# A change to a kernel

A Trainium2 kernel in Tile for eight cores. Each change is traced through the code before it is run; then its result is given, and at the end why.

## The inputs

From the reference program:

~~~python
kernel_name = 'mk_audio_tower_d1_tok_audfeat512_r4_32d3b5'
~~~

The reference program's inputs, by name, type and shape, before any split over the cores:

~~~text
x: bfloat16 [128, 256, 128]
L0_tok_W: bfloat16 [1, 128]
L0_tok_b: bfloat16 [1]
L0_attn_W_Q: bfloat16 [128, 128]
L0_attn_W_K: bfloat16 [128, 128]
L0_attn_W_V: bfloat16 [128, 128]
L0_attn_W_G: bfloat16 [128, 128]
L0_attn_W_O: bfloat16 [128, 128]
L0_attn_gn_weight: bfloat16 [128]
L0_attn_gn_bias: bfloat16 [128]
L0_ffn_Wg: bfloat16 [128, 8]
L0_ffn_W1: bfloat16 [8, 128, 512]
L0_ffn_b1: bfloat16 [8, 512]
L0_ffn_W2: bfloat16 [8, 512, 128]
L0_ffn_b2: bfloat16 [8, 128]
L0_ffn_ln_g: bfloat16 [128]
L0_ffn_ln_b: bfloat16 [128]
L0_ffn_out_g: bfloat16 [128]
L0_ffn_out_b: bfloat16 [128]
~~~

## The kernel

This version passes the check below.

~~~python
import heapq
import numpy as np
import ml_dtypes
from concourse import mybir
BF = mybir.dt.bfloat16
F32 = mybir.dt.float32
U32 = mybir.dt.uint32
I32 = mybir.dt.int32
ACT = mybir.ActivationFunctionType
OP = mybir.AluOpType
EPS = 1e-5
G = 2
NB = 16
NBG = NB // G
TG = 512 // G
TI = TG // 128
NBLK = 2 * NBG
PREP = 0.9
LEAD = 5
def input_shard_spec():
    return {"x": (("core_a", "core_b", "hbm"), None, None)}
class Plan:
    def __init__(self):
        self.free = {}
        self.now = 0.0
        self.lag = 0.0
        self.local = {}
        self.heap = []
        self.count = 0
    def op(self, eng, dur):
        nominal = self.local.get(eng, self.now)
        start = max(nominal, self.free.get(eng, 0.0))
        self.local[eng] = nominal + dur
        self.free[eng] = start + dur
        if eng != "P":
            self.lag = max(self.lag, start - nominal)
    def launch(self, t, gen, bias=0.0):
        heapq.heappush(self.heap, (t + bias, self.count, t, bias, gen))
        self.count += 1
    def run(self):
        while self.heap:
            _, k, t, bias, gen = heapq.heappop(self.heap)
            self.now, self.lag, self.local = t, 0.0, {}
            try:
                t = t + next(gen)
            except StopIteration:
                continue
            t += self.lag
            heapq.heappush(self.heap, (t + bias, k, t, bias, gen))
class Engine:
    def __init__(self, eng, key, plan):
        self.eng, self.key, self.plan = eng, key, plan
    def __getattr__(self, name):
        fn = getattr(self.eng, name)
        def call(*args, **kw):
            out = kw["out"] if "out" in kw else args[0]
            n = int(np.prod(out.shape[1:]))
            if self.key == "T":
                dur = 0.005 if "tile_position" in kw and out.shape[0] == 32 else 0.0007 * n + 0.01
            elif self.key == "S":
                dur = 0.055 + 0.00083 * n
            elif self.key == "V":
                dur = 0.066 + 0.00105 * n
            else:
                dur = 0.66 if kw.get("op") == OP.pow else 0.4
            self.plan.op(self.key, dur)
            return fn(*args, **kw)
        return call
def _consts():
    p = np.arange(128)
    ident = np.eye(128, dtype=np.float32)
    g16 = np.where((p[:, None] // 16) == np.arange(8)[None, :], 1.0 / 16, 0.0)
    gam = 1.0 - np.exp2(-5.0 - np.arange(8))
    t = np.arange(32)
    d = t[None, :] - t[:, None]
    decay = np.stack([np.where(d >= 0, np.exp(d * np.log(gm)), 0.0) * 0.25 for gm in gam], axis=1)
    decay = np.tile(decay.reshape(32, 256), (4, 1))
    dmask = np.zeros((128, NBLK), np.float32)
    rowoff = np.zeros((128, 1), np.float32)
    for i in range(NBLK):
        r = 32 * (i % 4) + i // 4
        dmask[r, i] = 1.0
        rowoff[r] = 128.0 * (i % 2)
    c1 = np.concatenate([ident, dmask, g16], axis=1).astype(ml_dtypes.bfloat16)
    bmask = ((p[:, None] // 32) % 2 == np.arange(2)[None, :]).astype(np.float32)
    iot = np.stack([2.0 * p, 2.0 * p + 1], axis=1)
    e8 = np.tile(np.arange(8)[None, :], (128, 1))
    cf = np.concatenate([iot, rowoff, np.full((128, 1), EPS), e8, np.full((128, 16), -0.5),
                         np.full((128, 4), 0.5), bmask], axis=1).astype(np.float32)
    return c1, cf, decay.astype(np.float32)
def kernel(tc, ins, outs):
    nc = tc.nc
    Y = nc.sync
    plan = Plan()
    V, S, P, T = nc.vector, nc.scalar, nc.gpsimd, nc.tensor
    x, out = ins["x"], outs[0]
    c1n, cfn, dcn = _consts()
    c1d = nc.inline_tensor(c1n, name="c1d")
    dcd = nc.inline_tensor(dcn, name="dcd")
    cfd = nc.inline_tensor(cfn, name="cfd")
    with tc.sbuf_pool(name="w", bufs=1) as wp, tc.sbuf_pool(name="s", bufs=1) as sp, \
            tc.psum_pool(name="ps", bufs=1) as pp:
        turn = [0, 0]
        def bank(k, shape, dt, name):
            return pp.tile(shape, dt, name=name, offset=2048 * k)
        def single(g, shape, dt, name):
            turn[g] += 1
            return bank(2 * g + turn[g] % 2, shape, dt, name)
        def double(k, shape, dt, name):
            return bank(4 + 2 * (k % 2), shape, dt, name)
        xs = wp.tile([128, NB, 2, 128], BF, name="xs")
        c1 = wp.tile([128, c1n.shape[1]], BF, name="c1")
        decay = wp.tile([128, 8, 32], F32, name="decay")
        cf = wp.tile([128, cfn.shape[1]], F32, name="cf")
        wz = wp.tile([128, 63], BF, name="wz")
        onesb = wp.tile([128, 128], BF, name="onesb")
        wkqg = wp.tile([128, 5, 128], BF, name="wkqg")
        wvi = wp.tile([128, 2, 128], BF, name="wvi")
        vz = [wp.tile([128, TI, 2, 4, 64], BF, name=f"vz{g}") for g in range(G)]
        onesrow = wp.tile([1, 512], BF, name="onesrow")
        o128 = wp.tile([1, 128], BF, name="o128")
        V.memset(onesb[:], 1.0)
        V.memset(wz[:], 0.0)
        V.memset(wkqg[:, 0:4, :], 0.0)
        for g in range(G):
            V.memset(vz[g][:], 0.0)
        V.memset(onesrow[:], 1.0)
        V.memset(o128[:], 1.0 / 128)
        vec = wp.tile([128, 4], BF, name="vec")
        col = lambda n: ins[n].rearrange("(d o) -> d o", o=1)
        wqkvg = wp.tile([128, 4, 128], BF, name="wqkvg")
        w1 = wp.tile([128, 8, 512], BF, name="w1")
        b1 = wp.tile([1, 4096], BF, name="b1")
        gnb = wp.tile([1, 128], BF, name="gnb")
        wg = wp.tile([128, 8], BF, name="wg")
        b2 = wp.tile([8, 128], BF, name="b2")
        wo0 = wp.tile([128, 128], BF, name="wo0")
        ogb = wp.tile([128, 2, 128], BF, name="ogb")
        w2 = wp.tile([128, 8, 4, 128], BF, name="w2")
        def load_x(q):
            Y.dma_start(out=xs[:, 4 * q:4 * q + 4, :, :].rearrange("p b r d -> p b (r d)"),
                        in_=x[4 * q:4 * q + 4].rearrange("b (p r) d -> p b (r d)", r=2))
        def load_w1(q):
            Y.dma_start(out=w1[:, 2 * q:2 * q + 2, :], in_=ins["L0_ffn_W1"][2 * q:2 * q + 2].rearrange("e d h -> d e h"))
        def load_w(eng, i):
            eng.dma_start(out=wqkvg[:, i, :], in_=ins["L0_attn_W_" + "KQVG"[i]][:, :])
        S.dma_start(out=c1[:], in_=c1d[:, :])
        load_x(0)
        load_x(1)
        S.dma_start(out=wz[:, 31:32], in_=ins["L0_tok_W"].rearrange("o d -> d o"))
        P.dma_start(out=vec[:, 0:1], in_=col("L0_ffn_ln_g"))
        load_w(Y, 2)
        S.dma_start(out=cf[:], in_=cfd[:, :])
        S.preload_act_table(ACT.Gelu_apprx_tanh)
        P.dma_start(out=vec[:, 1:2], in_=col("L0_ffn_ln_b"))
        load_w(Y, 1)
        load_w(P, 0)
        load_w1(0)
        P.dma_start(out=b1[:], in_=ins["L0_ffn_b1"].rearrange("(o e) h -> o (e h)", o=1))
        load_w1(1)
        load_w(P, 3)
        load_x(2)
        P.dma_start(out=vec[:, 2:3], in_=col("L0_attn_gn_weight"))
        load_x(3)
        P.dma_start(out=decay[:].rearrange("p h t -> p (h t)"), in_=dcd[:, :])
        Y.dma_start(out=wo0[:], in_=ins["L0_attn_W_O"][:, :])
        P.dma_start(out=gnb[:], in_=ins["L0_attn_gn_bias"].rearrange("(o d) -> o d", o=1))
        load_w1(2)
        load_w1(3)
        Y.dma_start(out=wg[:], in_=ins["L0_ffn_Wg"][:, :])
        Y.dma_start(out=b2[:], in_=ins["L0_ffn_b2"][:, :])
        Y.dma_start(out=ogb[:, 0, :], in_=ins["L0_ffn_out_g"].rearrange("(o d) -> o d", o=1).broadcast_to([128, 128]))
        Y.dma_start(out=ogb[:, 1, :], in_=ins["L0_ffn_out_b"].rearrange("(o d) -> o d", o=1).broadcast_to([128, 128]))
        for q in range(2):
            Y.dma_start(out=w2[:, 4 * q:4 * q + 4].rearrange("p e c d -> p e (c d)"),
                        in_=ins["L0_ffn_W2"][4 * q:4 * q + 4].rearrange("e (p c) d -> p e (c d)", c=4))
        identb, dmask, g16 = c1[:, 0:128], c1[:, 128:128 + NBLK], c1[:, 128 + NBLK:136 + NBLK]
        iot, rowoff, epsc, e8, mh, ph, bmask = (cf[:, 0:2], cf[:, 2:3], cf[:, 3:4], cf[:, 4:12], cf[:, 12:28], cf[:, 28:32],
                                                cf[:, 32:34])
        identf = wp.tile([128, 128], F32, name="identf")
        jcb = wp.tile([128, 128], BF, name="jcb")
        vecf = wp.tile([128, 4], F32, name="vecf")
        mm = wp.tile([128, 128], BF, name="mm")
        lnb128 = wp.tile([128, 1], F32, name="lnb128")
        wgf = wp.tile([128, 8], F32, name="wgf")
        wo = wp.tile([128, 128], BF, name="wo")
        w1p = wp.tile([128, 8, 512], BF, name="w1p")
        lng, lnb, gnw = (vecf[:, i:i + 1] for i in range(3))
        st = [dict() for _ in range(G)]
        def prep_a():
            V.tensor_scalar(out=jcb[:], in0=identb, scalar1=-1.0 / 128, scalar2=None, op0=OP.add)
            P.tensor_copy(out=wvi[:, 1, :], in_=identb)
            P.tensor_copy(out=identf[:], in_=identb)
            yield 2.4
            V.tensor_copy(out=vecf[:, 0:2], in_=vec[:, 0:2])
            V.tensor_scalar(out=lnb128[:], in0=lnb, scalar1=1.0 / 128, scalar2=None, op0=OP.mult)
            V.tensor_scalar(out=mm[:], in0=jcb[:], scalar1=lng, scalar2=lnb128[:], op0=OP.mult, op1=OP.add)
            yield 5.0
            P.tensor_copy(out=vecf[:, 2:3], in_=vec[:, 2:3])
            P.tensor_scalar(out=wo[:], in0=wo0[:], scalar1=0.5, scalar2=None, op0=OP.mult)
            yield 5.0
            P.tensor_copy(out=wgf[:], in_=wg[:])
        def centre():
            ps = bank(2, [128, 3, 128], F32, "wps")
            T.matmul(ps[:].rearrange("p a b -> p (a b)"), lhsT=jcb[:], rhs=wqkvg[:, 0:3].rearrange("p a b -> p (a b)"), start=True, stop=True)
            yield 0.6
            vs = wp.tile([128, 8], F32, name="vs")
            vc = wp.tile([128, 128], F32, name="vc")
            S.copy(out=vc[:], in_=ps[:, 2, :])
            yield 0.35
            V.tensor_reduce(out=vs[:], in_=vc[:].rearrange("p (h k) -> p h k", k=16), axis=mybir.AxisListType.X, op=OP.add)
            pr2 = lambda a: a.rearrange("p (g r k) -> p g r k", r=2, k=32)
            for r in range(2):
                S.copy(out=pr2(wkqg[:, 2 + r, :])[:, :, r, :], in_=pr2(ps[:, 1, :])[:, :, r, :])
            pr = lambda a: a.rearrange("p (h e k) -> p h e k", e=2, k=16)
            for e in range(2):
                S.copy(out=pr(wkqg[:, e, :])[:, :, e, :], in_=pr(ps[:, 0, :])[:, :, e, :])
            yield 0.35
            V.scalar_tensor_tensor(out=wvi[:, 0, :].rearrange("p (h k) -> p h k", k=16),
                                   in0=vs[:].unsqueeze(2).broadcast_to([128, 8, 16]), scalar=-1.0 / 16,
                                   in1=vc[:].rearrange("p (h k) -> p h k", k=16), op0=OP.mult, op1=OP.add)
        def warm(n):
            ps = bank(7, [128, 512], F32, "warm")
            for _ in range(n):
                T.matmul(ps[:].rearrange("p (a b) -> p a b", a=4), lhsT=onesb[:], rhs=onesb[:].unsqueeze(1).broadcast_to([128, 4, 128]), start=True, stop=True)
            yield 0.1
        def centre_gate():
            ps = bank(3, [128, 128], F32, "wpg")
            T.matmul(ps[:], lhsT=jcb[:], rhs=wqkvg[:, 3, :], start=True, stop=True)
            yield 0.4
            S.copy(out=wkqg[:, 4, :], in_=ps[:])
        def prep_w1(es, k):
            for e in es:
                ps = bank(k + e % 2, [128, 512], F32, "w1ps")
                T.matmul(ps[:], lhsT=mm[:], rhs=w1[:, e, :], start=True, stop=False)
                T.matmul(ps[:], lhsT=o128[:], rhs=b1[:, 512 * e:512 * e + 512], start=False, stop=True)
                yield PREP
                S.copy(out=w1p[:, e, :], in_=ps[:])
        def front(g):
            t, b0, s = str(g), g * NBG, st[g]
            sb = lambda shape, dt, name: sp.tile(shape, dt, name=name + t)
            xT = sb([128, NBG, 2, 128], BF, "xT")
            for q in range(2):
                dst = xT[:, 4 * q:4 * q + 4].rearrange("p b r t -> p (b r t)")
                tp = [bank((2 * q if g == 0 else (2, 6)[q]) + k, [128, 512], BF, "tp") for k in range(2)]
                for bl in range(4):
                    for r in range(2):
                        c = (bl % 2 * 2 + r) * 128
                        T.transpose(tp[bl // 2][:, c:c + 128], xs[:, b0 + 4 * q + bl, r, :], identb)
                if q == 0:
                    yield 1.0
                V.tensor_copy(out=dst[:, 0:512], in_=tp[0][:])
                S.copy(out=dst[:, 512:1024], in_=tp[1][:])
            yield 1.0
            sc = single(g, [128, 128], F32, "sc")
            for i in range(NBLK):
                bl, half = i // 2, i % 2
                j, k = i % 4, i // 4
                T.matmul(sc[32 * j:32 * j + 32, :].rearrange("p (t r) -> p r t", r=2), lhsT=wz[:, 31 - k:63 - k],
                         rhs=xT[:, bl, :, 64 * half:64 * half + 64],
                         start=(k == 0), stop=(k == NBLK // 4 - 1), tile_position=(0, 32 * j))
                if i == 7:
                    yield 0.8
            yield 0.5
            if g == 0:
                launch(0.0, prep_w1(range(0, 3), 6))
                launch(1.3, centre())
                launch(2.2, centre_gate())
            m = sb([128, 2, 8], F32, "m")
            idx = sb([128, 2, 8], U32, "idx")
            mr = sb([128, 128], F32, "mr")
            V.max(out=m[:, 0, :], in_=sc[:])
            yield 0.33
            V.match_replace(out=mr[:], in_to_replace=m[:, 0, :], in_values=sc[:], imm_value=-3.0e38)
            yield 0.2
            V.max_index(out=idx[:, 0, :], in_max=m[:, 0, :], in_values=sc[:])
            V.max(out=m[:, 1, :], in_=mr[:])
            yield 0.53
            V.max_index(out=idx[:, 1, :], in_max=m[:, 1, :], in_values=mr[:])
            yield 0.33
            ir = sb([128, NBLK, 16], BF, "ir")
            V.scalar_tensor_tensor(out=ir[:], in0=idx[:].rearrange("p a b -> p (a b)").unsqueeze(1).broadcast_to([128, NBLK, 16]),
                                   scalar=rowoff, in1=dmask.unsqueeze(2).broadcast_to([128, NBLK, 16]), op0=OP.add, op1=OP.mult)
            yield 0.55
            ib = single(g, [128, NBLK * 16], F32, "ib")
            T.matmul(ib[:], lhsT=onesb[:], rhs=ir[:].rearrange("p i j -> p (i j)"), start=True, stop=True)
            yield 0.4
            ibs = sb([128, NBLK * 16], BF, "ibs")
            S.copy(out=ibs[:], in_=ib[:])
            yield 0.42
            oh = sb([128, 2, NBG, 32], BF, "oh")
            for r in range(2):
                V.tensor_scalar(out=oh[:, r].rearrange("p b j -> p (b j)"), in0=ibs[:], scalar1=iot[:, r:r + 1], scalar2=None, op0=OP.is_equal)
            yield 0.55
            hp = single(g, [128, TG], F32, "hp")
            for b in range(NBG):
                for r in range(2):
                    T.matmul(hp[:, 32 * b:32 * b + 32], lhsT=xs[:, b0 + b, r, :], rhs=oh[:, r, b, :], start=(r == 0), stop=(r == 1))
            yield 0.65
            hT = sb([128, TG], BF, "hT")
            S.copy(out=hT[:], in_=hp[:])
            yield 0.45
            hv = []
            for i in range(TI):
                hv.append(single(g, [128, 2, 128], F32, f"hv{i}"))
                T.matmul(hv[i][:].rearrange("p a b -> p (a b)"), lhsT=hT[:, 128 * i:128 * i + 128],
                         rhs=wvi[:].rearrange("p a b -> p (a b)"), start=True, stop=True)
            kq = double(g, [128, 4, TG], F32, "kq")
            for i in (2, 3, 0, 1):
                T.matmul(kq[:, i, :], lhsT=wkqg[:, i, :], rhs=hT[:], start=True, stop=True)
            if g == 0:
                launch(0.0, prep_w1(range(3, 4), 6))
            yield 0.45
            s6 = sb([128, TI, 6], F32, "s6a")
            mv = sb([128, TI, 2], F32, "mva")
            for i in range(TI):
                V.bn_stats(out=s6[:, i, :], in_=hv[i][:, 1, :])
            yield 0.4
            for i in range(TI):
                V.bn_aggr(out=mv[:, i, :], in_=s6[:, i, :])
            kE = sb([128, 2, TG], BF, "kE")
            qT = sb([128, 2, TG], BF, "qT")
            S.copy(out=qT[:], in_=kq[:, 2:4, :])
            S.copy(out=kE[:], in_=kq[:, 0:2, :])
            yield 0.3
            ve = sb([128, TI], F32, "ve")
            r2 = sb([128, TI], F32, "r2")
            rs = sb([128, TI], F32, "rs")
            er = sb([128, TI], F32, "er")
            r2m = sb([128, TI, 2], F32, "r2m")
            V.tensor_scalar(out=ve[:], in0=mv[:, :, 1], scalar1=EPS, scalar2=None, op0=OP.add)
            yield 0.2
            P.tensor_tensor(out=rs[:], in0=ve[:], in1=mh[:, 0:TI], op=OP.pow)
            P.tensor_scalar(out=er[:], in0=ve[:], scalar1=EPS, scalar2=None, op0=OP.mult)
            V.reciprocal(out=r2[:], in_=ve[:])
            yield 0.2
            V.tensor_tensor(out=r2m[:], in0=r2[:].unsqueeze(2).broadcast_to([128, TI, 2]), in1=bmask.unsqueeze(1).broadcast_to([128, TI, 2]), op=OP.mult)
            yield 0.2
            for i in range(TI):
                src = hv[i][:, 0, :].rearrange("p (h e k) -> p h e k", e=2, k=16)
                dst = [vz[g][:, i, r].rearrange("p h (x k) -> p h x k", k=16)[:, :, ::3, :] for r in range(2)]
                for r in range(2):
                    if i == 0:
                        V.tensor_scalar(out=dst[r], in0=src, scalar1=r2m[:, i, r:r + 1], scalar2=None, op0=OP.mult)
                    else:
                        S.activation(out=dst[r], in_=src, func=ACT.Copy, scale=r2m[:, i, r:r + 1])
            pm = sb([128, 2, TI, 2, 2, 32], BF, "pm")
            s_ = double(g, [128, 2, 512], F32, "s_")
            for i in range(TI):
                for r in range(2):
                    for e in range(2):
                        for bl in range(4):
                            for gg in range(2):
                                b, c = 4 * i + bl, 32 * (4 * i + 2 * r + e)
                                T.matmul(s_[32 * bl:32 * bl + 32, gg, c:c + 32], lhsT=kE[64 * gg:64 * gg + 64, e, 32 * b:32 * b + 32],
                                         rhs=qT[64 * gg:64 * gg + 64, r, 32 * b:32 * b + 32], start=True, stop=True,
                                         tile_position=(64 * gg, 32 * bl))
            yield 0.6
            for i in range(TI):
                V.tensor_tensor(out=pm[:, :, i].rearrange("p g r e t -> p g (r e t)"), in0=s_[:, :, 128 * i:128 * i + 128],
                                in1=decay[:].rearrange("p (g h) t -> p g (h t)", g=2), op=OP.mult)
            xa = sb([128, TI, 128], BF, "xa")
            for i in range(TI):
                S.activation(out=xa[:, i, :], in_=hv[i][:, 1, :], func=ACT.Copy, scale=rs[:, i:i + 1])
            yield 0.85
            rp = double(g, [128, 2, 512], F32, "rp")
            for i in range(TI):
                for bp in range(2):
                    for e in range(2):
                        for hp_ in range(4):
                            for g2 in range(2):
                                c = 32 * (2 * i + bp)
                                T.matmul(rp[32 * hp_:32 * hp_ + 32, g2, c:c + 32], lhsT=vz[g][64 * g2:64 * g2 + 64, i, bp, hp_, 32 * e:32 * e + 32],
                                         rhs=pm[64 * g2:64 * g2 + 64, hp_ // 2, i, hp_ % 2, e, :], start=(e == 0), stop=(e == 1),
                                         tile_position=(64 * g2, 32 * hp_))
            R = single(g, [128, TG], BF, "R")
            for i in range(TI):
                T.transpose(R[:, 128 * i:128 * i + 128], xa[:, i, :], identb)
            yield 0.55
            rpv = rp[:, :, 0:128].rearrange("p g (i x) -> p i g x", i=TI)
            shp = lambda a: a.rearrange("p (i g x) -> p i g x", i=TI, g=2)
            sq = sb([128, TG], BF, "sq")
            S.activation(out=shp(sq[:]), in_=rpv, func=ACT.Square)
            yield 0.45
            rgb = single(g, [128, 512], F32, "rgb")
            vr = rgb[:, TG:TG + TI * 8].rearrange("p (i h) -> p i h", i=TI)
            for i in range(TI):
                T.matmul(vr[:, i, :], lhsT=sq[:, 128 * i:128 * i + 128], rhs=g16, start=True, stop=True)
            xaT = sb([128, TG], BF, "xaT")
            S.copy(out=xaT[:], in_=R[:])
            yield 0.35
            vre = sb([128, TI, 8], F32, "vre")
            rgt = sb([128, TI, 8], F32, "rgt")
            ta = sb([128, TI, 8], F32, "ta")
            rc = sb([128, TG], F32, "rc")
            V.tensor_tensor(out=vre[:], in0=vr, in1=er[:].unsqueeze(2).broadcast_to([128, TI, 8]), op=OP.add)
            yield 0.2
            V.tensor_scalar(out=rgt[:].bitcast(I32), in0=vre[:].bitcast(I32), scalar1=-0.5, scalar2=1597463007.0, op0=OP.mult, op1=OP.add)
            gp = single(g, [128, TG], F32, "gp")
            T.matmul(gp[:], lhsT=wkqg[:, 4, :], rhs=xaT[:], start=True, stop=False)
            T.matmul(gp[:], lhsT=gnb[:], rhs=onesrow[:, :TG], start=False, stop=False)
            yield 0.2
            if g == 0:
                launch(0.0, prep_w1(range(4, 5), 6))
            for k in range(2):
                V.tensor_tensor(out=ta[:], in0=rgt[:], in1=rgt[:], op=OP.mult)
                yield 0.21
                V.scalar_tensor_tensor(out=ta[:], in0=ta[:], scalar=-0.5, in1=vre[:], op0=OP.mult, op1=OP.mult)
                yield 0.21
                V.scalar_tensor_tensor(out=rgt[:], in0=ta[:], scalar=1.5, in1=rgt[:], op0=OP.add, op1=OP.mult)
                yield 0.21
            rgx = sb([128, TI, 8, 16], BF, "rgx")
            V.tensor_copy(out=rgx[:], in_=rgt[:].unsqueeze(3).broadcast_to([128, TI, 8, 16]))
            V.tensor_scalar(out=shp(rc[:]), in0=rpv, scalar1=gnw, scalar2=None, op0=OP.mult)
            yield 0.35
            for i in range(TI):
                T.matmul(rgb[:, 128 * i:128 * i + 128], lhsT=rgx[:, i].rearrange("p h k -> p (h k)"), rhs=identb, start=True, stop=True)
            yield 0.4
            nrm = sb([128, TG], BF, "nrm")
            V.tensor_tensor(out=nrm[:], in0=rgb[:, 0:TG], in1=rc[:], op=OP.mult)
            s["free"] = True
            yield 0.5
            T.matmul(gp[:], lhsT=identb, rhs=nrm[:], start=False, stop=True)
            yield 0.4
            th = sb([128, TG], F32, "th")
            S.activation(out=th[:], in_=gp[:], func=ACT.Tanh, scale=0.5)
            yield 0.42
            sil = sb([128, TG], BF, "sil")
            V.scalar_tensor_tensor(out=sil[:], in0=th[:], scalar=1.0, in1=gp[:], op0=OP.add, op1=OP.mult)
            h2 = single(g, [128, TI, 128], F32, "h2")
            yield 0.5
            for i in range(TI):
                T.matmul(h2[:, i, :], lhsT=sil[:, i::TI], rhs=wo[:], start=True, stop=False)
                T.matmul(h2[:, i, :], lhsT=hT[:, i::TI], rhs=identb, start=False, stop=True)
            if g == 0:
                launch(0.0, prep_w1(range(5, 8), 4))
            yield 0.6
            s6 = sb([128, TI, 6], F32, "s6b")
            mv2 = sb([128, TI, 2], F32, "mvb")
            for i in range(TI):
                V.bn_stats(out=s6[:, i, :], in_=h2[:, i, :])
            yield 0.4
            for i in range(TI):
                V.bn_aggr(out=mv2[:, i, :], in_=s6[:, i, :])
            yield 0.3
            v2 = sb([128, TI], F32, "v2")
            rz = sb([128, TI], F32, "rz")
            q = sb([128, TI], F32, "q")
            rho = sb([128, TI], F32, "rho")
            V.tensor_scalar(out=v2[:], in0=mv2[:, :, 1], scalar1=1.0 + EPS, scalar2=EPS * EPS, op0=OP.mult, op1=OP.add)
            yield 0.2
            P.tensor_tensor(out=rz[:], in0=v2[:], in1=mh[:, 0:TI], op=OP.pow)
            V.tensor_scalar(out=q[:], in0=mv2[:, :, 1], scalar1=EPS, scalar2=None, op0=OP.add)
            h2b = sb([128, TI, 128], F32, "h2b")
            V.tensor_tensor(out=h2b[:], in0=h2[:], in1=ogb[:, 1, :].unsqueeze(1).broadcast_to([128, TI, 128]), op=OP.add)
            V.reciprocal(out=q[:], in_=q[:])
            yield 0.9
            z = sb([128, TI, 128], F32, "z")
            zp = single(g, [128, TG], F32, "zp")
            for i in range(TI):
                V.tensor_scalar(out=z[:, i, :], in0=h2[:, i, :], scalar1=mv2[:, i, 0:1], scalar2=rz[:, i:i + 1], op0=OP.subtract, op1=OP.mult)
                yield 0.35
                T.transpose(zp[:, 128 * i:128 * i + 128], z[:, i, :], identf)
            yield 0.5
            zT = sb([128, TG], BF, "zT")
            S.activation(out=zT[:], in_=zp[:], func=ACT.Copy, bias=1.0)
            s["zT"] = zT
            yield 0.3
            xnT = sb([128, TG], F32, "xnT")
            V.tensor_scalar(out=xnT[:], in0=zp[:], scalar1=lng, scalar2=lnb, op0=OP.mult, op1=OP.add)
            V.tensor_tensor(out=q[:], in0=q[:], in1=v2[:], op=OP.mult)
            P.tensor_tensor(out=rho[:], in0=q[:], in1=ph[:, 0:TI], op=OP.pow)
            acc = sb([128, TI, 128], F32, "acc")
            for i in range(TI):
                P.tensor_scalar(out=acc[:, i, :], in0=z[:, i, :], scalar1=rho[:, i:i + 1], scalar2=None, op0=OP.mult)
            yield 0.6
            lp = single(g, [128, TI, 8], F32, "lp")
            for i in range(TI):
                T.matmul(lp[:, i, :], lhsT=xnT[:, 128 * i:128 * i + 128], rhs=wgf[:], start=True, stop=True)
            yield 0.6
            mx = sb([128, TI, 8], F32, "mx")
            mi = sb([128, TI, 8], U32, "mi")
            for i in range(TI):
                V.max(out=mx[:, i, :], in_=lp[:, i, :])
            yield 0.29
            dl = sb([128, TI, 2], F32, "dl")
            V.tensor_tensor(out=dl[:], in0=mx[:, :, 0:2], in1=mx[:, :, 0:2][:, :, ::-1], op=OP.subtract)
            for i in range(TI):
                V.max_index(out=mi[:, i, :], in_max=mx[:, i, :], in_values=lp[:, i, :])
            yield 0.2
            cn = sb([128, TI, 2], F32, "cn")
            S.activation(out=cn[:], in_=dl[:], func=ACT.Tanh, scale=0.5)
            ee = sb([128, TI, 2, 8], F32, "ee")
            cw = sb([128, TI, 8], F32, "cw")
            cq = sb([128, TI, 2], F32, "cq")
            for k in range(2):
                V.tensor_tensor(out=ee[:, :, k, :], in0=e8.unsqueeze(1).broadcast_to([128, TI, 8]),
                                in1=mi[:, :, k:k + 1].broadcast_to([128, TI, 8]), op=OP.is_equal)
            yield 0.3
            V.tensor_scalar(out=cq[:], in0=cn[:], scalar1=0.5, scalar2=0.5, op0=OP.mult, op1=OP.add)
            yield 0.2
            V.tensor_tensor(out=ee[:], in0=ee[:], in1=cq[:].unsqueeze(3).broadcast_to([128, TI, 2, 8]), op=OP.mult)
            yield 0.25
            V.tensor_tensor(out=cw[:], in0=ee[:, :, 0, :], in1=ee[:, :, 1, :], op=OP.add)
            s.update(cw=cw, acc=acc, h2b=h2b)
            yield 0.3
            cp = single(g, [8, TG], F32, "cp")
            for i in range(TI):
                T.transpose(cp[:, 128 * i:128 * i + 128], cw[:, i, :], identf)
            yield 0.5
            cT = sb([8, TG], BF, "cT")
            V.tensor_copy(out=cT[:], in_=cp[:])
            yield 0.5
            bp_ = single(g, [128, TI, 128], F32, "bp")
            for i in range(TI):
                T.matmul(bp_[:, i, :], lhsT=cT[:, 128 * i:128 * i + 128], rhs=b2[:], start=True, stop=True)
            yield 0.45
            V.tensor_tensor(out=acc[:], in0=acc[:], in1=bp_[:], op=OP.add)
            s["bias"] = True
        items = [(g, e) for g in range(G) for e in range(8)]
        hbs = {}
        def moe_up():
            for k, (g, e) in enumerate(items):
                while "zT" not in st[g] or k - LEAD > len(hbs_done):
                    yield 0.1
                hb = hbs[k] = sp.tile([128, 4, TG], BF, name="hb", tag="hb", bufs=LEAD + 2)
                ps = double(k, [128, 4, TG], F32, "hps")
                for c in range(4):
                    T.matmul(ps[:, c, :], lhsT=w1p[:, e, c::4], rhs=st[g]["zT"][:], start=True, stop=True)
                yield 0.7
                S.activation(out=hb[:], in_=ps[:], func=ACT.Gelu_apprx_tanh)
                yield 0.3
        hbs_done = []
        def moe_down():
            for k, (g, e) in enumerate(items):
                s = st[g]
                while "cw" not in s or len(hbs) < min(k + 3, 16):
                    yield 0.1
                op_ = single(0, [128, TI, 128], F32, "op")
                for i in range(TI):
                    for c in range(4):
                        T.matmul(op_[:, i, :], lhsT=hbs[k][:, c, 128 * i:128 * i + 128], rhs=w2[:, e, c, :], start=(c == 0), stop=(c == 3))
                hbs_done.append(k)
                yield 0.75
                for i in range(TI):
                    V.scalar_tensor_tensor(out=s["acc"][:, i, :], in0=op_[:, i, :], scalar=s["cw"][:, i, e:e + 1], in1=s["acc"][:, i, :], op0=OP.mult, op1=OP.add)
                if e == 7:
                    s["done"] = True
                yield 0.3
        def finish(g):
            s = st[g]
            while "done" not in s or "bias" not in s:
                yield 0.1
            t = str(g)
            acc, h2b = s["acc"], s["h2b"]
            s6 = sp.tile([128, TI, 6], F32, name="s6c" + t)
            mv3 = sp.tile([128, TI, 2], F32, name="mvc" + t)
            for i in range(TI):
                V.bn_stats(out=s6[:, i, :], in_=acc[:, i, :])
            yield 0.5
            for i in range(TI):
                V.bn_aggr(out=mv3[:, i, :], in_=s6[:, i, :])
            yield 0.5
            r3 = sp.tile([128, TI], F32, name="r3" + t)
            if g == G - 1:
                S.activation(out=r3[:], in_=mv3[:, :, 1], func=ACT.Abs_reciprocal_sqrt, bias=epsc, scale=1.0)
            else:
                V.tensor_scalar(out=r3[:], in0=mv3[:, :, 1], scalar1=EPS, scalar2=None, op0=OP.add)
                P.tensor_tensor(out=r3[:], in0=r3[:], in1=mh[:, 0:TI], op=OP.pow)
            u = sp.tile([128, TI, 128], F32, name="u" + t)
            o = sp.tile([128, TI, 128], BF, name="o" + t)
            for i in range(TI):
                V.scalar_tensor_tensor(out=u[:, i, :], in0=acc[:, i, :], scalar=mv3[:, i, 0:1], in1=ogb[:, 0, :], op0=OP.subtract, op1=OP.mult)
                yield 0.5
            yield 0.5
            for i in range(TI):
                V.scalar_tensor_tensor(out=o[:, i, :], in0=u[:, i, :], scalar=r3[:, i:i + 1], in1=h2b[:, i, :], op0=OP.mult, op1=OP.add)
                yield 0.5
            s["o"] = o
        V, S, P, T = Engine(V, "V", plan), Engine(S, "S", plan), Engine(P, "P", plan), Engine(T, "T", plan)
        def launch(dt, gen, bias=0.0):
            plan.launch(plan.now + dt, gen, bias)
        launch(9.0, warm(6))
        launch(11.5, prep_a())
        launch(11.6, front(0))
        launch(18.9, front(1), 0.15)
        launch(17.6, moe_up(), 0.2)
        launch(17.6, moe_down(), 0.25)
        launch(30.0, finish(0), 0.4)
        launch(30.0, finish(1))
        engines = {mybir.EngineType.PE, mybir.EngineType.DVE, mybir.EngineType.Activation, mybir.EngineType.Pool}
        with tc.manual_schedule(engines=engines):
            plan.run()
        ev = [wp.tile([128, 8, TI * 128], BF, name=f"every{g}") for g in range(G)]
        orow = out.rearrange("b t d -> (b t) d").rearrange("(r g p i) d -> g p r (i d)", r=8, g=G, p=128)
        with tc.collective(replica_groups=[list(range(8))], shared_outs=[e[:] for e in ev], sems=G) as cc:
            sems = cc.sems
            for g in range(G):
                cc.remote_dma_broadcast_einops(ev[g][:], st[g]["o"][:].rearrange("p i d -> p (i d)"), remote_sem=sems[g], repeat="R p f -> S p R f")
            for g in range(G):
                cc.wait_inc(sems[g], 16, acquire=[ev[g][:]])
                Y.dma_start(out=orow[g], in_=ev[g][:])
~~~

## The check

Each version is built for the chip and then run in the instruction-level simulator with its race detector on. The run must end, and the outputs must be finite and agree with the reference within bounds. A version can fail by a data race, a semaphore race, a deadlock, NaN or inf, wrong values, a read of memory that it has not written, or a refusal by the build. The simulator fills memory that was never written with NaN and refuses most reads of bytes that still belong to an earlier tile. Tile gives a tile its slot at its first write; tiles of one tag take their slots in the order in which the code first writes them, while other ready work may be reordered; a deadlock over slots is found when the kernel is built. The race detector takes semaphore waits and drains, with what follows from them, as order. Queue order serves between TensorE's matmuls and transposes, except in the row-tile case below; on another engine it does not order a compute instruction's write after an earlier compute instruction's read, whatever the distance. It also counts as data races, when nothing orders them, two engines on one PSUM bank and 32-partition quadrant, reads included; two matmuls from different row tiles of one tiling mode into one bank and quadrant; and two Pool instructions in which different Q7 cores both read or both write the same 16 partitions, the cores being counted from each operand's start partition. A wait on an engine's compute instruction covers its earlier compute instructions. Most reads of SBUF or PSUM bytes last written under another tensor's name are refused, padding included.

## Change 1, to the kernel above

~~~diff
--- before.py
+++ after.py
@@ -235,12 +235,16 @@
                 T.matmul(ps[:], lhsT=mm[:], rhs=w1[:, e, :], start=True, stop=False)
                 T.matmul(ps[:], lhsT=o128[:], rhs=b1[:, 512 * e:512 * e + 512], start=False, stop=True)
                 yield PREP
+                while e >= 2 and "ibs" not in st[0]:
+                    yield 0.1
                 S.copy(out=w1p[:, e, :], in_=ps[:])
         def front(g):
             t, b0, s = str(g), g * NBG, st[g]
             sb = lambda shape, dt, name: sp.tile(shape, dt, name=name + t)
             xT = sb([128, NBG, 2, 128], BF, "xT")
             for q in range(2):
+                while g == 1 and q == 1 and "hT" not in st[0]:
+                    yield 0.1
                 dst = xT[:, 4 * q:4 * q + 4].rearrange("p b r t -> p (b r t)")
                 tp = [bank((2 * q if g == 0 else (2, 6)[q]) + k, [128, 512], BF, "tp") for k in range(2)]
                 for bl in range(4):
@@ -287,6 +291,7 @@
             yield 0.4
             ibs = sb([128, NBLK * 16], BF, "ibs")
             S.copy(out=ibs[:], in_=ib[:])
+            s["ibs"] = ibs
             yield 0.42
             oh = sb([128, 2, NBG, 32], BF, "oh")
             for r in range(2):
@@ -299,17 +304,16 @@
             yield 0.65
             hT = sb([128, TG], BF, "hT")
             S.copy(out=hT[:], in_=hp[:])
+            s["hT"] = hT
             yield 0.45
             hv = []
             for i in range(TI):
                 hv.append(single(g, [128, 2, 128], F32, f"hv{i}"))
                 T.matmul(hv[i][:].rearrange("p a b -> p (a b)"), lhsT=hT[:, 128 * i:128 * i + 128],
                          rhs=wvi[:].rearrange("p a b -> p (a b)"), start=True, stop=True)
-            kq = double(g, [128, 4, TG], F32, "kq")
-            for i in (2, 3, 0, 1):
-                T.matmul(kq[:, i, :], lhsT=wkqg[:, i, :], rhs=hT[:], start=True, stop=True)
-            if g == 0:
-                launch(0.0, prep_w1(range(3, 4), 6))
+            qk = [bank(4 + 2 * g + i, [128, 2, TG], F32, "qk") for i in range(2)]
+            for i in range(4):
+                T.matmul(qk[i // 2][:, i % 2, :], lhsT=wkqg[:, (i + 2) % 4, :], rhs=hT[:], start=True, stop=True)
             yield 0.45
             s6 = sb([128, TI, 6], F32, "s6a")
             mv = sb([128, TI, 2], F32, "mva")
@@ -320,8 +324,8 @@
                 V.bn_aggr(out=mv[:, i, :], in_=s6[:, i, :])
             kE = sb([128, 2, TG], BF, "kE")
             qT = sb([128, 2, TG], BF, "qT")
-            S.copy(out=qT[:], in_=kq[:, 2:4, :])
-            S.copy(out=kE[:], in_=kq[:, 0:2, :])
+            S.copy(out=qT[:], in_=qk[0][:])
+            S.copy(out=kE[:], in_=qk[1][:])
             yield 0.3
             ve = sb([128, TI], F32, "ve")
             r2 = sb([128, TI], F32, "r2")
@@ -583,7 +587,7 @@
         launch(9.0, warm(6))
         launch(11.5, prep_a())
         launch(11.6, front(0))
-        launch(18.9, front(1), 0.15)
+        launch(18.3, front(1), 0.4)
         launch(17.6, moe_up(), 0.2)
         launch(17.6, moe_down(), 0.25)
         launch(30.0, finish(0), 0.4)
~~~

### Trace

1. Hunks in order.
 - `prep_w1`: a host-side loop `while e >= 2 and "ibs" not in st[0]` delays the ScalarE copy out of `w1ps` (banks 6/7 or 4/5) into `w1p[:, e, :]`.
 - `front`, top: for g=1, q=1 the transposes into `tp` (banks 6, 7) are traced only after `"hT"` is in `st[0]`.
 - `front`, after the `ibs` copy: `s["ibs"] = ibs`.
 - `front`, after the `hT` copy: `s["hT"] = hT`. `kq` (two banks, 4-5 or 6-7) becomes two one-bank tiles `qk[0]`, `qk[1]` at banks 4+2g and 5+2g. The two lines `if g == 0: launch(0.0, prep_w1(range(3, 4), 6))` are removed.
 - The `qT` and `kE` copies read `qk[0]` and `qk[1]`.
 - `front(1)` launches at 18.3 with bias 0.4, instead of 18.9 with 0.15.

2. Can the host loops spin for ever? `"ibs"` is set by `front(0)`, which enters neither new loop: its guard needs `g == 1`. It runs down to `s["ibs"] = ibs`, and then to `s["hT"] = hT`, without waiting on another generator. Each poll advances its own time by 0.1, so the heap reaches `front(0)`. The loops end.

3. Bank 6 under the delayed copy. `prep_w1(range(0, 3), 6)` gives e=0 bank 6, e=1 bank 7, e=2 bank 6. Nominal times: `front(0)` starts at 11.6, launches this prep near 14.9, and sets `"ibs"` near 17.2. The e=2 matmuls come near 14.9 + 2×0.9 = 16.7, its copy near 17.6. Who else wants bank 6 meanwhile? `tp` of `front(1)` at q=1 does, but it needs `"hT"`, set about 1.6 after `"ibs"` (0.42 + 0.55 + 0.65). The e=2 poll sees `"ibs"` within about 0.1 plus any lag, so its copy is traced ahead of that reuse. `moe_up` needs `zT`, much later. No reader is left behind a new owner here.

4. `qk` geometry. `[128, 2, TG]` F32 is 2×256×4 = 2048 bytes, one bank. Loop i=0: `qk[0][:, 0]`, weight (0+2)%4 = 2; i=1: `qk[0][:, 1]`, weight 3; i=2: `qk[1][:, 0]`, weight 0; i=3: `qk[1][:, 1]`, weight 1. So `qk[0]` holds q (old indices 2:4) and `qk[1]` holds k (0:2). `S.copy(out=qT[:], in_=qk[0][:])` and `kE` from `qk[1]` match in shape [128, 2, 256] and meaning. Each matmul has `start=True, stop=True`. The Trainium skill's PSUM page says a `first_mm` clears bits over the whole bank, not data; nothing accumulates across the two halves, so the second start harms nothing.

5. Bank owners around `qk`. For g=0, banks 4 and 5 have no earlier user in the printed code before `front(0)` arrives near 19.3. Next is `s_ = double(0, ...)` at bank 4 across both banks, written after `kE` and `qT` are copied, since its operands are those copies. For g=1, banks 6 and 7: earlier users are `warm` (bank 7), the preps of e=0..2, `tp` of `front(1)` itself, and e=4 of `prep_w1(range(4, 5), 6)` (bank 6). e=4 launches near 24.3 with its copy near 25.2; `qk` of g=1 falls near 26.0. Even if lag overlapped them, the ScalarE copy of e=4 does not depend on a later `qk` matmul, so no cycle of waits closes through its own operand.

6. The earlier start of `front(1)`. At q=0 it uses banks 2, 3 near 18.3. `centre` (bank 2) launches near 16.2 and its last `ps` read is traced near 17.2; `centre_gate` (bank 3) launches near 17.1 and copies near 17.5. Both are before 18.3 by nominal time, with lag eating some margin. If they did overlap, the copies' own operands would still need only work already issued. `front(1)` uses `single(1)` on banks 2 and 3, `front(0)` banks 0 and 1: unchanged.

7. The removed launch. The question is whether another line writes `w1p[:, 3, :]`. List every call of `prep_w1`:
 - `launch(0.0, prep_w1(range(0, 3), 6))`, unchanged, as its region lies outside every hunk: e = 0, 1, 2.
 - `launch(0.0, prep_w1(range(3, 4), 6))`: deleted.
 - `launch(0.0, prep_w1(range(4, 5), 6))`: e = 4.
 - `launch(0.0, prep_w1(range(5, 8), 4))`: e = 5, 6, 7.
 The hunk offsets (+4, +5, +4, +4) agree with the printed lines, and no hunk widens `range(0, 3)`.

8. The only write of `w1p` is `S.copy(out=w1p[:, e, :], in_=ps[:])` in `prep_w1`. The memsets name `onesb`, `wz`, `wkqg`, `vz`, `onesrow`, `o128`, and none names `w1p`. DMA fills `w1`, a different tile. So bytes e=3, which are 512 bf16 = 1024 bytes per partition at offset 3072 of each row, get no write in the whole kernel.

9. Who reads them? `moe_up`, items k = 0..15: k=0 is (0,0), reading `w1p[:, 0, c::4]`, written; k=1 and k=2 likewise. k=3 is (0,3): `T.matmul(ps[:, c, :], lhsT=w1p[:, e, c::4], ...)` with e=3, c = 0..3, covers all 512 columns of the unwritten row. k=11, (1,3), does so again. There is no guard for expert routing: every expert is computed and weighted by `cw`. A zero weight does not hide the read either, since the matmul itself consumes the bytes and 0 × NaN stays NaN in `acc`.

10. Could something else stop it first? The gates: `"zT"` comes from `front`, `hbs_done` from `moe_down`; at k=3, `k - LEAD` is -2, so no stall. Tile has a write for the tile `w1p` (e=0), so it has its slot; the missing part waits on nobody, so no deadlock arises from the missing producer. The new operands (ScalarE reading PSUM, bf16 out to SBUF) are legal.

11. Weighing. The waits, the bank split and the launch time close. The unwritten expert 3 is certain on every schedule: the TensorE load at k=3 takes memory that nothing wrote, filled with NaN. The resulting NaN in the output would be its consequence, so the read of never-written memory ranks first and NaN second. Forecast: the version fails on the read of `w1p[:, 3, :]`.

Verdict before the run: it reads memory that it has not written, or goes out of bounds (chance of passing: 3 in 100).

### Result

The version deadlocked.

~~~text
concourse.bass_interp.DeadlockException: Deadlock detected!
Tile hps_843 (needed by I-844, InstMatmult from kernel.py::67) is waiting for a slot of tag 'offset=12288 bytes=4096 bufs=1 align_bytes=32' of pool 'ps' (bufs=1); all of that tag's slots are held by rp_771.
If the tiles on a line above must be live at the same time, raise bufs= for their tag or give some of them another tag.
If tiles on the same bytes must be live at the same time, give one of them other bytes, for example with offset= or a larger ring window.
Core 0, ins I-845, InstMatmult from kernel.py::67 deadlocked waiting for instruction I-844, InstMatmult from kernel.py::67 to start in instruction I-845
Core 0, ins I-846, InstMatmult from kernel.py::67 deadlocked waiting for instruction I-844, InstMatmult from kernel.py::67 to start in instruction I-846
~~~

## Trying a fix

Offset 12288 is bank 6, and 4096 bytes make banks 6 and 7. Only `double(1, ...)` gives `rp` that place, so `rp_771` belongs to `front(1)`, and `hps_843` is an odd item of `moe_up`, likely k=1. PE is held at I-844 until `rp_771` is last read, by the `rc` line. VectorE reaches `rc` only after `vre`, which needs the `vr` matmuls. After `rp_771` come 64 matmuls, `R` and two transposes, which leaves too few numbers before 843 for those matmuls, so they stand behind I-844: a cycle. The change shifted this order, which nothing enforced. Odd items must be traced after `rc`. Expert 3, found unwritten in steps 7 to 9, needs its launch back, and the other users of banks 6 and 7 need the same kind of order.

~~~diff
--- before.py
+++ after.py
@@ -239,4 +239,5 @@
                     yield 0.1
                 S.copy(out=w1p[:, e, :], in_=ps[:])
+                st[0]["w", e] = True
         def front(g):
             t, b0, s = str(g), g * NBG, st[g]
@@ -244,5 +245,5 @@
             xT = sb([128, NBG, 2, 128], BF, "xT")
             for q in range(2):
-                while g == 1 and q == 1 and "hT" not in st[0]:
+                while g == 1 and q == 1 and not ("hT" in st[0] and ("w", 3) in st[0]):
                     yield 0.1
                 dst = xT[:, 4 * q:4 * q + 4].rearrange("p b r t -> p (b r t)")
@@ -268,5 +269,5 @@
             yield 0.5
             if g == 0:
-                launch(0.0, prep_w1(range(0, 3), 6))
+                launch(0.0, prep_w1(range(0, 4), 6))
                 launch(1.3, centre())
                 launch(2.2, centre_gate())
@@ -312,4 +313,6 @@
                 T.matmul(hv[i][:].rearrange("p a b -> p (a b)"), lhsT=hT[:, 128 * i:128 * i + 128],
                          rhs=wvi[:].rearrange("p a b -> p (a b)"), start=True, stop=True)
+            while g == 1 and ("w", 4) not in st[0]:
+                yield 0.1
             qk = [bank(4 + 2 * g + i, [128, 2, TG], F32, "qk") for i in range(2)]
             for i in range(4):
@@ -417,4 +420,5 @@
             V.tensor_copy(out=rgx[:], in_=rgt[:].unsqueeze(3).broadcast_to([128, TI, 8, 16]))
             V.tensor_scalar(out=shp(rc[:]), in0=rpv, scalar1=gnw, scalar2=None, op0=OP.mult)
+            s["rc"] = rc
             yield 0.35
             for i in range(TI):
@@ -526,5 +530,5 @@
         def moe_up():
             for k, (g, e) in enumerate(items):
-                while "zT" not in st[g] or k - LEAD > len(hbs_done):
+                while "zT" not in st[g] or k - LEAD > len(hbs_done) or (k % 2 == 1 and "rc" not in st[1]):
                     yield 0.1
                 hb = hbs[k] = sp.tile([128, 4, TG], BF, name="hb", tag="hb", bufs=LEAD + 2)
~~~

Every read of `rp` is now traced before an odd `hps` takes banks 6 and 7, so the cycle cannot form there. Expert 3 is written through bank 7 before `front(1)` reuses it, and expert 4 leaves bank 6 before `qk`. The new host loops wait only for work that never waits on them. The risk is that the shifted plan crosses some other pair of owners, in banks 0 to 3 or between `w1ps` and the first `hps` in banks 4 and 5. Chance of passing: 77 in 100.

The patched version passed the check.

The pass confirms that the build gets past the slot and that every read of `w1p` now finds written bytes; nothing was run on a chip. The patch cures the fault and gives up odd items overlapping group 1's attention before `rc`. That odd items must be traced after `rc` was stated too strictly: it is enough that nothing which `rc` needs, directly or through any ordered engine's queue, stands behind the new `hps`. Tracing `rc` first is a simple way to make sure of that. No run tested the gates on experts 3 and 4 alone, or which line shifted the order. Banks 4 and 5, between `prep_w1(range(5, 8), 4)` and the first `hps`, still rest on timing.

## Why change 1 failed

The rule comes from the message and the code: tiles on the same bytes cannot be live at the same time, and under `manual_schedule` each listed engine keeps the traced order. All that the last read of the old tile needs from the queue of the new tile's first write, directly or through the work ahead of that read on its own engine, must therefore be traced ahead of that write. Before the change only planned times kept this pair apart, since `moe_up` tested group 0's `zT` and `hbs_done` alone.

On a chip. The build stops while the instructions are being ordered, so no program exists and nothing reaches a chip.

The trace in hindsight. No step set `hps` against `rp`. Step 10 closed deadlock only for the missing writer of `w1p` and the stall test at k=3. Step 3 put `moe_up` aside as "much later", and step 5 followed bank 6 only as far as `qk`. Step 6 treated the moved launch as touching banks 2 and 3 only. Step 11 then summed up that the waits, the bank split and the launch time close, which is false, and its forecast named a read that the build never reached.

The printed yields put group 1's `rp` at 18.3 + 10.91 = 29.21 and its last read `rc` at 32.22, or 32.62 with the bias of 0.4. Group 0's `zT` falls at 11.6 + 20.09 = 31.69, so k=1 comes up near 32.7 with its bias of 0.2 included, since a poll timed 31.5 is taken at 31.7 and already finds `zT`. That is about 0.1 after `rc` and about 2.1 after the `vr` matmuls (30.61 with the bias). Such margins, before any `lag`, are no protection, and `"free"` was set but never tested. Lag, which these sums omit, decides the exact interleaving.

Steps 7 to 9 found a true second fault: nothing writes expert 3. The patched version widens the first launch to `range(0, 4)` for it. That fault's own failure was not run, since the build stopped first.

To carry over. When a hand-ordered kernel's launch time, bias or stalls change, list every pair of tiles on the same bytes across generators and find the line that keeps everything which the last read of one needs, directly or through its own queue, from standing behind the first write of the other. Tracing that last read first is enough. A difference of planned times is no such line.
